# A change to a kernel

A Trainium2 kernel in Tile. Each change is traced through the code before it is run; then its result is given, and at the end why.

## The inputs

From the reference program:

~~~python
kernel_name = 'mk_sandwich_d1_jaxref_r4_4a7449'
_drawn_inputs = setup_inputs
def setup_inputs(seed: int=0):
    np.random.seed(seed)
    _w = jnp.asarray
    def _L0_attn_setup():
        import jax, jax.numpy as jnp
        import numpy as np
        import math
        HIDDEN = 512
        NUM_HEADS = 16
        HEAD_SIZE = HIDDEN // NUM_HEADS
        BATCH = 2
        SEQ = 512
        key = jax.random.key(seed)
        k_x, k_wq, k_bq, k_wo, k_bo = jax.random.split(key, 5)
        scale_in = 1.0 / math.sqrt(HIDDEN)
        return {'x': jax.random.normal(k_x, (BATCH, SEQ, HIDDEN), dtype=jnp.float32), 'Wqkv': jax.random.normal(k_wq, (HIDDEN, 3 * HIDDEN), dtype=jnp.float32) * scale_in, 'bqkv': jax.random.normal(k_bq, (3 * HIDDEN,), dtype=jnp.float32) * 0.01, 'Wo': jax.random.normal(k_wo, (HIDDEN, HIDDEN), dtype=jnp.float32) * scale_in, 'bo': jax.random.normal(k_bo, (HIDDEN,), dtype=jnp.float32) * 0.01}
    _L0_attn_in = _L0_attn_setup()
    def _L0_ffn_setup():
        import jax, jax.numpy as jnp
        import numpy as np
        ZERO_POINT = 128.0
        def _dequant(wq, scale):
            return (wq.astype(jnp.float32) - ZERO_POINT) * scale[:, None]
        key = jax.random.key(seed)
        ks = jax.random.split(key, 7)
        H, I = (512, 2048)
        B, S = (2, 512)
        hidden_state = jax.random.normal(ks[0], (B, S, H), dtype=jnp.float32)
        gate_w = jax.random.randint(ks[1], (I, H), 0, 64, dtype=jnp.int32)
        up_w = jax.random.randint(ks[2], (I, H), 0, 64, dtype=jnp.int32)
        down_w = jax.random.randint(ks[3], (H, I), 0, 64, dtype=jnp.int32)
        gate_scale = jax.random.uniform(ks[4], (I,), dtype=jnp.float32) * 0.02
        up_scale = jax.random.uniform(ks[5], (I,), dtype=jnp.float32) * 0.02
        down_scale = jax.random.uniform(ks[6], (H,), dtype=jnp.float32) * 0.02
        return {'hidden_state': hidden_state, 'gate_w': gate_w, 'gate_scale': gate_scale, 'up_w': up_w, 'up_scale': up_scale, 'down_w': down_w, 'down_scale': down_scale}
    _L0_ffn_in = _L0_ffn_setup()
    _d = {'L0_attn_x': _L0_attn_in['x'], 'L0_attn_Wqkv': _L0_attn_in['Wqkv'], 'L0_attn_bqkv': _L0_attn_in['bqkv'], 'L0_attn_Wo': _L0_attn_in['Wo'], 'L0_attn_bo': _L0_attn_in['bo'], 'L0_ffn_gate_w': _L0_ffn_in['gate_w'], 'L0_ffn_gate_scale': _L0_ffn_in['gate_scale'], 'L0_ffn_up_w': _L0_ffn_in['up_w'], 'L0_ffn_up_scale': _L0_ffn_in['up_scale'], 'L0_ffn_down_w': _L0_ffn_in['down_w'], 'L0_ffn_down_scale': _L0_ffn_in['down_scale']}
    _x0 = _d['L0_attn_x']
    _d['L0_attn_x'] = jax.random.normal(jax.random.fold_in(jax.random.key(seed), 1), (4, 1024, 512), dtype=_x0.dtype)
    del _x0
    return _d
def setup_inputs(seed=0):
    import zlib
    import numpy as np
    out = dict(_drawn_inputs(seed))
    spreads = {}
    factors = {}
    for name, (base, spread) in spreads.items():
        noise = np.random.default_rng([zlib.crc32(name.encode()), seed]).standard_normal(out[name].shape)
        drawn = base * np.exp(spread * noise) if base else spread * noise
        out[name] = jnp.asarray(drawn.astype(out[name].dtype))
    for name, factor in factors.items():
        out[name] = (out[name] * factor).astype(out[name].dtype)
    return out
~~~

## The kernel

This version passes the check below.

~~~python
import math
from contextlib import ExitStack
import concourse.bass as bass
import concourse.tile as tile
from concourse import mybir
from concourse.bass import ts
from concourse.masks import make_identity
from concourse._compat import with_exitstack
F32 = mybir.dt.float32
F32R = mybir.dt.float32r
BF16 = mybir.dt.bfloat16
I32 = mybir.dt.int32
AF = mybir.ActivationFunctionType
ALU = mybir.AluOpType
AX = mybir.AxisListType
P = 128
MASKED = -10000.0
ZERO_POINT = 128.0
EPS = 1e-5
EXACT = 4096.0 - ZERO_POINT
@with_exitstack
def tile_attn_ffn_sandwich(
    ctx: ExitStack,
    tc: tile.TileContext,
    x: bass.AP,
    wqkv: bass.AP,
    bqkv: bass.AP,
    wo: bass.AP,
    bo: bass.AP,
    gate_wt: bass.AP,
    gate_s: bass.AP,
    up_wt: bass.AP,
    up_s: bass.AP,
    down_wt: bass.AP,
    down_s: bass.AP,
    out: bass.AP,
):
    nc = tc.nc
    B, S, H = x.shape
    I = gate_wt.shape[1]
    HC = H // P
    D = 32
    HPB = P // D
    NJ = S // P
    NT = B * NJ
    IC = I // P
    GT = 4
    RSQ = 1.0 / math.sqrt(D)
    IB = 256
    pre = {}
    keep = ctx.enter_context(tc.tile_pool(name="keep", bufs=1))
    dram = ctx.enter_context(
        tc.tile_pool(name="between", bufs=1, space=bass.MemoryType.DRAM)
    )
    x2 = dram.tile([B, S, H], F32, tag="x2", name="x2")
    x3 = dram.tile([B, S, H], F32, tag="x3", name="x3")
    ident = keep.tile([P, P], F32, tag="ident", name="ident")
    make_identity(nc, ident)
    minus_half = keep.tile([P, 1], F32, tag="minus_half", name="minus_half")
    nc.gpsimd.memset(minus_half, -0.5)
    def mean_rstd(pool, tiles, name):
        n = len(tiles)
        mv = pool.tile([P, n, 2], F32, tag="mv", name=f"mv_{name}")
        for i, t in enumerate(tiles):
            st = pool.tile([P, 6], F32, tag="st", name=f"st_{name}_{i}")
            nc.vector.bn_stats(st, t)
            nc.vector.bn_aggr(mv[:, i, :], st)
        rs = pool.tile([P, n], F32, tag="rs", name=f"rs_{name}")
        nc.gpsimd.tensor_scalar_add(rs, mv[:, :, 1], EPS)
        nc.gpsimd.tensor_tensor(
            mv[:, :, 1], rs, minus_half.to_broadcast((P, n)), ALU.pow
        )
        return mv
    def normalized(dst, src, mv, i):
        nc.vector.tensor_scalar(
            dst, src, mv[:, i, 0:1], mv[:, i, 1:2], ALU.subtract, ALU.mult
        )
    def turned_load(dst, src):
        for k in range(4):
            nc.sync.dma_start(
                dst[k * 32 : (k + 1) * 32].rearrange("i c (a r) -> i c a r", r=32),
                src.rearrange("(a i) (c k r) -> k i c a r", i=32, k=4, r=32)[k],
            )
    def weight_blocks(k):
        return (
            gate_wt.rearrange("(c p) i -> p c i", p=P)[:, :, ts(k, IB)],
            up_wt.rearrange("(c p) i -> p c i", p=P)[:, :, ts(k, IB)],
            down_wt.rearrange("(k p) h -> p k h", p=P)[:, ts(k, IB // P), :],
        )
    with ExitStack() as actx:
        pctx = actx.enter_context(ExitStack())
        wproj = pctx.enter_context(tc.tile_pool(name="a_proj", bufs=1))
        pxn = pctx.enter_context(tc.tile_pool(name="a_xn", bufs=3))
        def right(name, bufs):
            return actx.enter_context(tc.tile_pool(name=name, bufs=bufs, side="right"))
        e1, e2, e3, p4 = right("a_e1", 1), right("a_e2", 2), right("a_e3", 3), right("a_4", 4)
        cpool = right("a_w", 1)
        p1, p2, p3 = right("a_1", 1), right("a_2", 2), right("a_3", 3)
        ppt = right("a_pt", 3)
        ps_st = actx.enter_context(
            tc.tile_pool(name="a_st", bufs=1, space=bass.MemoryType.PSUM)
        )
        ps_big = actx.enter_context(
            tc.tile_pool(name="a_big", bufs=2, space=bass.MemoryType.PSUM)
        )
        ps_acc = actx.enter_context(
            tc.tile_pool(name="a_acc", bufs=1, space=bass.MemoryType.PSUM)
        )
        ps_own = actx.enter_context(
            tc.tile_pool(name="a_own", bufs=1, space=bass.MemoryType.PSUM)
        )
        wsrc = wqkv.rearrange("(c p) n -> p c n", p=P)
        w_in = {}
        def load_w(hb, parts):
            for which in parts:
                t = wproj.tile([P, HC, P], F32, tag=f"w{which}{hb}", name=f"w{which}{hb}")
                o = which * H + hb * P
                nc.scalar.dma_start(t, wsrc[:, :, o : o + P])
                w_in[which, hb] = t
        wo_sb = cpool.tile([P, HC, H], F32, tag="wo", name="wo_sb")
        b_sb = cpool.tile([P, 3 * HC], F32, tag="b_in", name="b_sb")
        bo_sb = e1.tile([P, H], F32, tag="bo", name="bo_sb")
        nc.scalar.dma_start(b_sb, bqkv)
        load_w(0, range(2))
        rest = [lambda: load_w(0, [2])]
        for hb in range(1, HC):
            rest += [lambda hb=hb, k=k: load_w(hb, [k]) for k in range(3)]
        rest += [
            lambda: nc.scalar.dma_start(wo_sb, wo.rearrange("(c p) n -> p c n", p=P)),
            lambda: nc.scalar.dma_start(bo_sb, bo.to_broadcast((P, H))),
        ]
        bq_sb = cpool.tile([P, HC], F32, tag="bq", name="bq_sb")
        nc.vector.tensor_scalar_mul(bq_sb, b_sb[:, :HC], RSQ)
        ident_bf = cpool.tile([P, P], BF16, tag="ident_bf", name="ident_bf")
        nc.vector.tensor_copy(ident_bf, ident)
        bound = cpool.tile([P, P], F32, tag="bound", name="bound")
        nc.gpsimd.memset(bound, 3.0e38)
        nc.gpsimd.affine_select(
            out=bound, in_=bound, compare_op=ALU.is_ge, fill=MASKED, base=0,
            pattern=[[-1, P]], channel_multiplier=1,
        )
        zero = cpool.tile([P, 1], F32, tag="zero", name="zero")
        nc.gpsimd.memset(zero, 0.0)
        masked = cpool.tile([P, 1], F32, tag="masked", name="masked")
        nc.gpsimd.memset(masked, MASKED)
        ones = cpool.tile([P, D], F32, tag="ones", name="ones")
        nc.gpsimd.memset(ones, 1.0)
        ones_bf = cpool.tile([P, P], BF16, tag="ones_bf", name="ones_bf")
        nc.gpsimd.memset(ones_bf, 1.0)
        sel = cpool.tile([P, P], BF16, tag="sel", name="sel")
        nc.gpsimd.memset(sel, 0.0)
        for h in range(HPB):
            nc.gpsimd.memset(sel[h * D : h * D + 3, h * D : (h + 1) * D], 1.0)
        behind = e1.tile([P, S], F32, tag="behind", name="behind")
        nc.gpsimd.iota(
            behind, pattern=[[-1, S]], base=S - 1, channel_multiplier=0,
            allow_small_or_imprecise_dtypes=True,
        )
        vl = e1.tile([P, S + 1], F32, tag="vl", name="vl")
        nc.gpsimd.memset(vl[:, S : S + 1], 0.0)
        least = [
            cpool.tile([P, 4, HPB], F32, tag=f"least{g}", name=f"least{g}")
            for g in range(S // 512)
        ]
        for g, t in enumerate(least):
            nc.gpsimd.memset(t, -MASKED)
        nc.gpsimd.affine_select(
            out=least[-1], in_=least[-1], compare_op=ALU.is_gt, fill=3.0e38,
            base=4 * P - 1, pattern=[[-P, 4], [0, HPB]], channel_multiplier=-1,
        )
        left = cpool.tile([P, 4, HPB, D], F32, tag="left", name="left")
        nc.gpsimd.memset(left, 0.0)
        upper = left.bitcast(BF16)[:, :, :, 1::2]
        blocks = [
            src[r * P : (r + 1) * P, k * 512 : (k + 1) * 512]
            for src in (gate_wt, up_wt, down_wt)
            for r in range(src.shape[0] // P)
            for k in range(src.shape[1] // 512)
        ]
        fits = keep.tile([1, 1], I32, tag="fits", name="fits")
        greatest = keep.tile([P, len(blocks)], F32, tag="greatest", name="greatest")
        v_turned = dram.tile([B, HC, 2, P, 512], F32, tag="v_turned", name="v_turned")
        actx.enter_context(
            tc.manual_schedule(
                engines={
                    mybir.EngineType.PE, mybir.EngineType.Activation,
                    mybir.EngineType.DVE, mybir.EngineType.Pool, mybir.EngineType.SP,
                }
            )
        )
        G = S // 512
        steps = [(b, hb, g) for b in range(B) for hb in range(HC) for g in range(G)]
        at = {}
        n_periods = 0
        for step in steps:
            at[step] = n_periods
            n_periods += 4 * (step[2] + 1)
        direct = steps[-2:]
        WAIT = 1
        LEAD = 12
        state = {"p": -LEAD}
        begun = []
        def begin(ahead, f):
            begun.append((state["p"] + ahead, f))
        def begin_due():
            for t, f in [w for w in begun if w[0] <= state["p"]]:
                begun.remove((t, f))
                f()
        later = []
        def beside(shape, name, dtype=F32):
            state["banks"] = state.get("banks", 0) + 1
            first = state.get("first", False) and not state.get("last")
            state["first"] = False
            pool, tag = (ps_own, "own") if first else (ps_big, "big")
            return pool.tile(shape, dtype, tag=tag, name=name)
        def by_columns(out, pairs):
            for c, (lhsT, rhs) in enumerate(pairs):
                for k in range(P // D):
                    nc.tensor.matmul(
                        out[k * D : (k + 1) * D, :],
                        lhsT=lhsT[:, k * D : (k + 1) * D],
                        rhs=rhs,
                        start=(c == 0),
                        stop=(c == len(pairs) - 1),
                    )
        def maxima(step, jj, k, halves, alone=False):
            b, hb, g = step
            if ("nm", step) not in state:
                state["nm", step] = e3.tile(
                    [P, 2, 4, HPB], F32, tag="nm", name=f"nm_{b}_{hb}_{g}"
                )
            nm = state["nm", step]
            qT, kT = state["q", b, hb], state["k", b, hb]
            j = 4 * g + jj
            n = min((j + 1) * P - 512 * k, 512)
            for u in halves:
                pool, tag = (ps_st, "st") if alone and u else (ps_big, "big")
                sc = pool.tile(
                    [P, 2, 512], F32, tag=tag,
                    name=f"sc_{b}_{hb}_{j}_{k}_{u}",
                )
                for h in (2 * u, 2 * u + 1):
                    nc.tensor.matmul(
                        sc[:, h % 2, :n],
                        lhsT=qT[h * D : (h + 1) * D, ts(j, P)],
                        rhs=kT[h * D : (h + 1) * D, 512 * k : 512 * k + n],
                        start=True,
                        stop=True,
                    )
                if k == g:
                    nc.vector.tensor_tensor(
                        sc[:, :, n - P : n], sc[:, :, n - P : n],
                        bound.unsqueeze(1).to_broadcast((P, 2, P)), ALU.min,
                    )
                nc.vector.tensor_reduce(
                    nm[:, k, jj, 2 * u : 2 * u + 2], sc[:, :, :n], AX.X, ALU.max, negate=True
                )
        def shift_parts(step):
            g = step[2]
            nm = state["nm", step]
            m = nm[:, 0]
            if g:
                nc.vector.tensor_tensor(m, m, nm[:, 1], ALU.min)
            nc.vector.tensor_tensor(left[:, :, :, 0], m, least[g], ALU.min)
            for k in range(2):
                nc.vector.tensor_tensor(
                    left[:, :, :, k + 1], left[:, :, :, k], upper[:, :, :, k], ALU.subtract
                )
        def shift_rows(step):
            b, hb, g = step
            pm = beside([P, 4, P], f"pm_{b}_{hb}_{g}", BF16)
            for jj in range(4):
                nc.tensor.transpose(
                    pm[:, jj, :], upper[:, jj].rearrange("p h d -> p (h d)"), ident_bf
                )
            mT = p2.tile([P, 512], BF16, tag="mT", name=f"mT_{b}_{hb}_{g}")
            nc.scalar.copy(mT, pm.rearrange("p j n -> p (j n)"))
            state["mT", step] = mT
        def masked_part(step):
            b, hb, g = step
            mT = state["mT", step]
            pb = beside([P, 512], f"pb_{b}_{hb}_{g}")
            nc.tensor.matmul(pb, lhsT=sel, rhs=mT, start=True, stop=True)
            t1 = e2.tile([P, 512], F32, tag="t1", name=f"t1_{b}_{hb}_{g}")
            nc.scalar.activation(t1, pb, AF.Exp, bias=masked)
            t2 = e2.tile([P, 512], F32, tag="t2", name=f"t2_{b}_{hb}_{g}")
            def counts():
                if g == G - 1:
                    nc.gpsimd.memset(t1[:, 511:512], 0.0)
                nc.gpsimd.tensor_tensor(t2, behind[:, ts(g, 512)], t1, ALU.mult)
            def sums():
                nc.gpsimd.tensor_tensor(t1, t1, vl[:, 512 * g + 1 : 512 * g + 513], ALU.mult)
            def shared():
                sums()
                emitted["shared", step] = state["p"]
            later[:0] = (counts, shared)
            state["extra", step] = t1, t2
        def weights(step, c, halves):
            b, hb, g = step
            qT, kT, mT = state["q", b, hb], state["k", b, hb], state["mT", step]
            q0 = max(c * P, 512 * g)
            n = 512 * (g + 1) - q0
            st = {}
            for u in halves:
                pool, tag = (ps_big, "big") if u and len(halves) > 1 else (ps_st, "st")
                st[u] = pool.tile([P, 2, 512], F32, tag=tag, name=f"st_{b}_{hb}_{g}_{c}_{u}")
            heads = [h for u in halves for h in (2 * u, 2 * u + 1)]
            for h in heads:
                nc.tensor.matmul(
                    st[h // 2][:, h % 2, :n],
                    lhsT=ones_bf[h * D : h * D + 3, :],
                    rhs=mT[h * D : h * D + 3, 512 - n :],
                    start=True,
                    stop=False,
                )
            for h in heads:
                nc.tensor.matmul(
                    st[h // 2][:, h % 2, :n],
                    lhsT=kT[h * D : (h + 1) * D, ts(c, P)],
                    rhs=qT[h * D : (h + 1) * D, q0 : q0 + n],
                    start=False,
                    stop=True,
                )
            if ("pT", step, c) not in state:
                to_sum = c == 0
                state["pT", step, c] = (e2 if to_sum else ppt).tile(
                    [P, HPB, 512], F32, tag="sum" if to_sum else "pT", name=f"pT_{b}_{hb}_{g}_{c}"
                )
                if to_sum:
                    state["sum", step] = state["pT", step, c]
            for u in halves:
                pT = state["pT", step, c][:, 2 * u : 2 * u + 2, :]
                nc.scalar.activation(pT[:, :, :n], st[u][:, :, :n], AF.Exp)
                if c >= 4 * g:
                    nc.gpsimd.affine_select(
                        out=pT[:, :, :P], in_=pT[:, :, :P], compare_op=ALU.is_ge, fill=0.0,
                        base=0, pattern=[[0, 2], [1, P]], channel_multiplier=-1,
                    )
        def width(step, c):
            return 512 * (step[2] + 1) - max(c * P, 512 * step[2])
        def values(step, c):
            b, hb, g = step
            v, pT, n = state["vt", b, hb], state["pT", step, c], width(step, c)
            if c == 0:
                state["po"] = ps_acc.tile([P, 512], F32, tag="po", name=f"po_{b}_{hb}_{g}")
            if step in direct:
                if c == 0:
                    state["pd"] = ps_own.tile([P, 512], F32, tag="own", name=f"pd_{b}_{hb}_{g}")
                sums(state["pd"], pT, n, c == 0, c == 4 * g + 3)
            for h in range(HPB):
                nc.tensor.matmul(
                    state["po"][h * D : (h + 1) * D, 512 - n :],
                    lhsT=v[:, c, h * D : (h + 1) * D],
                    rhs=pT[:, h, :n],
                    start=(c == 0),
                    stop=(c == 4 * g + 3),
                )
        def sums(pd, pT, n, start=True, stop=True):
            for h in range(HPB):
                nc.tensor.matmul(
                    pd[h * D : (h + 1) * D, 512 - n :],
                    lhsT=ones,
                    rhs=pT[:, h, :n],
                    start=start,
                    stop=stop,
                )
        def add_up(step, c, wide):
            if c == 0 or c == 4 * step[2] + 3 or step in direct or wide != (c <= 4 * step[2]):
                return
            n = width(step, c)
            for k in range(0, HPB, 2):
                total, pT = (t[:, k : k + 2] for t in (state["sum", step], state["pT", step, c]))
                if wide:
                    nc.gpsimd.dma_start(total, pT, accum_op=ALU.add)
                else:
                    nc.gpsimd.tensor_tensor(
                        total[:, :, 512 - n :], total[:, :, 512 - n :], pT[:, :, :n], ALU.add
                    )
        def finish(step):
            b, hb, g = step
            if g == 0:
                state["o", b, hb] = (p2 if hb < HC - 1 else p1).tile(
                    [P, S], F32, tag=f"o{hb}", name=f"o_{b}_{hb}"
                )
            o = state["o", b, hb]
            t1, t2 = state.pop(("extra", step))
            assert ("shared", step) in emitted
            if step == steps[-1]:
                def quarter(k):
                    q, p, s = t1[:, ts(k, P)], o[:, ts(4 * g + k, P)], t2[:, ts(k, P)]
                    nc.vector.tensor_tensor(s, state["pd"][:, ts(k, P)], s, ALU.add)
                    nc.vector.reciprocal(s, s)
                    nc.vector.tensor_tensor(q, state["po"][:, ts(k, P)], q, ALU.add)
                    nc.vector.tensor_tensor(p, q, s, ALU.mult)
                quarter(0)
                for k in range(1, 4):
                    state["quarter", b, 4 * g + k - 1] = lambda k=k: quarter(k)
                return
            nc.vector.tensor_tensor(t1, state["po"], t1, ALU.add)
            state["quotients", step] = t1, t2
            if step in direct:
                quotients(step)
        def quotients(step):
            b, hb, g = step
            o = state["o", b, hb]
            t1, t2 = state.pop(("quotients", step))
            if step in direct:
                pd = state["pd"]
            else:
                pd = beside([P, 512], f"pd_{b}_{hb}_{g}")
                sums(pd, state.pop(("sum", step)), 512, True, False)
                sums(pd, state["pT", step, 4 * g + 3], P, False, True)
            nc.vector.tensor_tensor(t2, pd, t2, ALU.add)
            def divide(k):
                if k < 4:
                    nc.vector.reciprocal(t2[:, ts(k, P)], t2[:, ts(k, P)])
                if k > 0:
                    q = ts(k - 1, P)
                    nc.gpsimd.tensor_tensor(
                        o[:, ts(4 * g + k - 1, P)], t1[:, q], t2[:, q], ALU.mult
                    )
            for k in range(5):
                later.append(lambda k=k: divide(k))
        def ln_load(b, j):
            xr = e3.tile([P, H], F32, tag="xr", name=f"xr_{b}_{j}")
            nc.sync.dma_start(xr, x[b, j * P : (j + 1) * P, :])
            state["xr", b, j] = xr
        def ln_stats(b, j):
            state["mv", b, j] = mean_rstd(p4, [state["xr", b, j]], f"a{b}_{j}")
        def ln_norm(b, j):
            xn = e2.tile([P, H], F32, tag="xn", name=f"xn_{b}_{j}")
            normalized(xn, state.pop(("xr", b, j)), state.pop(("mv", b, j)), 0)
            state["xn", b, j] = xn
        def ln_turn(b, j):
            half, i = divmod(j, NJ // 2)
            if i == 0:
                state["xnT", b, half] = pxn.tile(
                    [P, HC, S // 2], F32, tag="xnT", name=f"xnT_{b}_{half}"
                )
            xn = state.pop(("xn", b, j))
            pt = beside([P, HC, P], f"xt_{b}_{j}")
            for c in range(HC):
                nc.tensor.transpose(pt[:, c, :], xn[:, ts(c, P)], ident)
            nc.scalar.copy(state["xnT", b, half][:, :, ts(i, P)], pt)
        def project(b, hb, which, q):
            xnT = state["xnT", b, q // 2]
            name = "qkv"[which], b, hb
            if name not in state:
                state[name] = (p3 if which < 2 else p1).tile(
                    [P, S], F32, tag=f"in{which}", name=f"in_{b}_{hb}_{which}"
                )
            pq = beside([P, 256], f"pq_{b}_{hb}_{which}_{q}")
            by_columns(
                pq, [(w_in[which, hb][:, c, :], xnT[:, c, ts(q % 2, 256)]) for c in range(HC)]
            )
            t = state[name][:, ts(q, 256)]
            if which == 0:
                nc.scalar.activation(t, pq, AF.Identity, bias=bq_sb[:, hb : hb + 1], scale=RSQ)
            else:
                bias = b_sb[:, which * HC + hb : which * HC + hb + 1]
                nc.scalar.activation(t, pq, AF.Identity, bias=bias)
        def turn_v(b, hb, half):
            if half == 0:
                state["vt", b, hb] = p2.tile([P, NJ, P], F32, tag="vt", name=f"vt_{b}_{hb}")
            vt = state["vt", b, hb][:, 4 * half : 4 * half + 4, :]
            nc.vector.transpose(
                vt, state["v", b, hb][:, ts(half, 512)].rearrange("p (c n) -> p c n", n=P)
            )
            kept = v_turned[b, hb, half]
            def back():
                for k in range(4):
                    nc.sync.dma_start(
                        vt[k * D : (k + 1) * D].rearrange("i c (h d) -> i c h d", d=D),
                        kept.rearrange("(h i) (c k d) -> k i c h d", i=D, k=4, d=D)[k],
                    )
            begin(1, lambda: nc.sync.dma_start(kept.rearrange("p (c n) -> p c n", n=P), vt))
            begin(2, back)
        def later_v(b, hb):
            nc.vector.tensor_tensor_scan(
                vl[:, S - 1 :: -1], state.pop(("v", b, hb))[:, ::-1],
                zero.to_broadcast((P, S)), 0.0, ALU.add, ALU.add,
            )
        def project_out(b, j, half):
            if half == 0:
                state.pop("keep_rows", lambda: None)()
                xo = e2.tile([P, H], F32, tag="xo", name=f"xo_{b}_{j}")
                nc.sync.dma_start(xo, x[b, j * P : (j + 1) * P, :])
                state["y"] = e2.tile([P, H], F32, tag="y", name=f"y_{b}_{j}"), xo
            y, xo = state["y"]
            py = beside([P, 256], f"py_{b}_{j}_{half}")
            by_columns(
                py, [(state["o", b, c][:, ts(j, P)], wo_sb[:, c, ts(half, 256)]) for c in range(HC)]
            )
            nc.vector.tensor_tensor(y[:, ts(half, 256)], py, bo_sb[:, ts(half, 256)], ALU.add)
            if half == 0 and ("quarter", b, j) in state:
                state.pop(("quarter", b, j))()
            if half == 1:
                if ("ymv", b, j - 1) in state:
                    store_out(b, j - 1)
                state["rows at", b, j] = state["p"]
                state["ymv", b, j] = mean_rstd(p4, [y], f"o{b}_{j}"), y, xo
        def store_out(b, j):
            mv, y, xo = state.pop(("ymv", b, j))
            normalized(y, y, mv, 0)
            nc.gpsimd.tensor_tensor(xo, xo, y, ALU.add)
            def keep_rows():
                if state.pop(("kept", b, j), None):
                    nc.sync.dma_start(x2[b, j * P : (j + 1) * P, :], xo)
            state["kept", b, j] = True
            state["keep_rows"] = keep_rows
            if state["p"] < n_periods - 2:
                begin(1, keep_rows)
            else:
                keep_rows()
        def look_load(n):
            if n < len(blocks):
                state["look", n] = e1.tile([P, 512], I32, tag="look", name=f"look_{n}")
                nc.sync.dma_start(state["look", n], blocks[n])
        def look(n):
            nc.vector.tensor_reduce(
                greatest[:, n : n + 1], state.pop(("look", n)), AX.X, ALU.max,
                apply_absolute_value=True,
            )
            begin(1, lambda: look_load(n + 1))
        def load_raw(k, what, place):
            shape = [P, IB // P, H] if what == "d" else [P, HC, IB]
            t = pre["stage"].tile(shape, I32, tag=f"raw_{place}", name=f"raw_{what}{k}")
            nc.sync.dma_start(t, weight_blocks(k)["gud".index(what)])
            return t
        def ffn_begin():
            pctx.close()
            pool = ctx.enter_context(tc.tile_pool(name="pre", bufs=1))
            tiles = {
                "gs": [P, IC], "us": [P, IC], "ds": [P, H], "rows": [P, GT, H],
                "hi": [P, HC, GT * P], "lo": [P, HC, GT * P],
                "g": [P, HC, IB], "u": [P, HC, IB], "d": [P, IB // P, H],
            }
            for k, shape in tiles.items():
                dtype = F32 if k in ("gs", "us", "ds", "rows") else F32R
                pre[k] = pool.tile(shape, dtype, tag=f"pre_{k}", name=f"pre_{k}")
            pre["stage"] = ctx.enter_context(tc.tile_pool(name="pre_raw", bufs=1))
            for i in range(GT):
                nc.sync.dma_start(pre["rows"][:, i, :], x2[0, i * P : (i + 1) * P, :])
            pre["raw"] = [load_raw(0, "g", 0), load_raw(0, "u", 1)]
            nc.sync.dma_start(pre["gs"], gate_s)
            nc.sync.dma_start(pre["us"], up_s)
            nc.sync.dma_start(pre["ds"], down_s.to_broadcast((P, H)))
        def ffn_stage(i):
            if i < GT:
                state["mv2", i] = mean_rstd(p4, [pre["rows"][:, i, :]], f"f{i}")
            if i > 1:
                xn = state.pop(("xn2", i - 2))
                pt = beside([P, HC, P], f"xt2_{i - 2}")
                for c in range(HC):
                    nc.tensor.transpose(pt[:, c, :], xn[:, ts(c, P)], ident)
                hi, lo = (pre[k][:, :, ts(i - 2, P)] for k in ("hi", "lo"))
                nc.scalar.copy(hi, pt)
                nc.vector.tensor_tensor(lo, pt, hi, ALU.subtract)
            if 0 < i <= GT:
                xn = e2.tile([P, H], F32, tag="xn", name=f"xn2_{i - 1}")
                normalized(xn, pre["rows"][:, i - 1, :], state.pop(("mv2", i - 1)), 0)
                state["xn2", i - 1] = xn
            if i < 3:
                k = "gud"[i]
                nc.vector.tensor_scalar_add(pre[k], pre["raw"].pop(0), -ZERO_POINT)
                pre["raw"].append(load_raw(*((0, "d", 0), (1, "u", 1), (1, "g", 0))[i]))
            if i == 3:
                pre["raw"].reverse()
        def check_weights():
            pf = beside([P, P], "pf")
            most = p4.tile([P, 1], F32, tag="most", name="most")
            nc.vector.tensor_reduce(most, greatest, AX.X, ALU.max)
            nc.tensor.transpose(pf[:1, :], most, ident)
            top = p4.tile([1, 1], F32, tag="top", name="top")
            nc.vector.tensor_reduce(top, pf[:1, :], AX.X, ALU.max)
            nc.vector.tensor_scalar(fits, top, EXACT, None, ALU.is_le)
        FULL = 1.75
        lanes = {k: [] for k in ("qk", "v", "out")}
        whole = {k: [] for k in ("rows", "ln", "turn", "scan")}
        emitted = {}
        def put(lane, cost, due, ready, f, *args):
            lane.append((cost, due, ready, f, args))
        def count(what):
            emitted[what] = emitted.get(what, 0) + 1
        def in_piece(b, hb, which, q):
            project(b, hb, which, q)
            count(("v" if which == 2 else "qk", b, hb))
        def ln_stage(b, j):
            if j < NJ:
                ln_load(b, j)
            if 0 <= j - 1 < NJ:
                ln_stats(b, j - 1)
            if 0 <= j - 2 < NJ:
                ln_norm(b, j - 2)
            if 0 <= j - 3 < NJ:
                ln_turn(b, j - 3)
            count(("ln", b))
        def normed(b, q):
            return emitted.get(("ln", b), 0) >= NJ // 2 * (q // 2 + 1) + 3
        def turn_piece(b, hb, half):
            turn_v(b, hb, half)
            if half:
                free = emitted.get(("shared", steps[steps.index((b, hb, 0)) - 1]), -99) + 2
                put(whole["scan"], 0, at[b, hb, 0] - 1, lambda p: p >= free, later_v, b, hb)
        NQ = S // 256
        for b in range(B):
            here, after = at[b, 0, 0], at[b, 0, 0] + n_periods // B
            for j in range(NJ + 3):
                put(whole["ln"], 0, here - 24,
                    lambda p, b=b, j=j, t=here - 46: p >= t and (
                        j - 3 < NJ // 2 or b == 0 or emitted.get(("v", b - 1, HC - 1), 0) >= 2
                    ),
                    ln_stage, b, j)
            for hb in range(HC):
                i = at[b, hb, 0]
                for q in range(NQ):
                    for which in range(2):
                        put(lanes["qk"], FULL, i - LEAD - 1 + (4 if q >= NQ // 2 else 0),
                            lambda p, b=b, i=i, q=q: p >= i - 24 and normed(b, q),
                            in_piece, b, hb, which, q)
                early = 2 if (b, hb) == (B - 1, HC - 1) else 0
                for q in range(NQ):
                    put(lanes["v"], FULL, i - 5 - 2 * early,
                        lambda p, b=b, i=i - early, q=q: p >= i - 11 and normed(b, q),
                        in_piece, b, hb, 2, q)
                for half in range(2):
                    put(whole["turn"], 0, i - 2,
                        lambda p, b=b, hb=hb, half=half, n=NQ // 2 * (half + 1):
                            emitted.get(("v", b, hb), 0) >= n
                            and (not half or at[b, hb, 0] == 0
                                 or ("shared", steps[steps.index((b, hb, 0)) - 1]) in emitted),
                        turn_piece, b, hb, half)
            for j in range(NJ):
                for half in range(2):
                    due = after + 39
                    put(lanes["out"], FULL, min(due, n_periods - 1 if j < 4 else n_periods + 9),
                        lambda p, t=after - 4 + WAIT if j < 4 else after + 4 + WAIT: p >= t,
                        project_out, b, j, half)
            put(lanes["out"], 0.1, due + 1,
                lambda p, b=b: state.get(("rows at", b, NJ - 1), p) < p, store_out, b, NJ - 1)
        def heads(of, p):
            return sorted(
                (lane[0][1], k) for k, lane in of.items() if lane and lane[0][2](p)
            )
        def piece(lane):
            cost, due, ready, f, args = lane.pop(0)
            f(*args)
            return cost
        spare = [0.0]
        def rate(p):
            may = sorted(w[:2][::-1] for lane in lanes.values() for w in lane if w[2](p))
            got = total = 0.0
            for due, cost in may:
                total += cost
                got = max(got, total / max(due + 1 - p, 1))
            if p < at[1, 0, 0] - 4:
                return got
            left = sum(w[0] for lane in lanes.values() for w in lane if w[1] < n_periods)
            return max(got, left / max(n_periods - p, 1))
        def fill(p, most):
            while most > 0:
                ahead = heads(lanes, p)
                if not ahead:
                    spare[0] = min(spare[0], FULL)
                    return
                due, k = ahead[0]
                if spare[0] < lanes[k][0][0] / 2 and due > p:
                    return
                spare[0] -= piece(lanes[k])
                state["filled"] = p
                most -= 1
        def fill_whole(p):
            ahead = sorted(heads(whole, p), key=lambda h: h[1] not in ("rows", "scan"))
            banks = state.get("banks", 0)
            if ahead:
                piece(whole[ahead[0][1]])
            return state.get("banks", 0) > banks
        while emitted.get(("ln", 0)) != NJ + 3:
            piece(whole["ln"])
            if emitted["ln", 0] >= NJ:
                rest.pop(0)()
            turned = emitted["ln", 0] - 3
            if turned > 0 and turned % 2 == 0:
                for _ in range(2):
                    piece(lanes["qk"])
        assert emitted["qk", 0, 0] == 2 * NQ
        units = []
        for step in steps:
            g = step[2]
            units += [(step, jj, 0) for jj in range(4) if g]
            units += [(step, jj, g) for jj in (3, 2, 1, 0)]
        tiles = [(step, c) for step in steps for c in range(4 * (step[2] + 1))]
        ends = {at[step] + 4 * (step[2] + 1) + WAIT: step for step in steps[:-2]}
        looks = iter(range(len(blocks)))
        look_load(0)
        for p in range(-LEAD, n_periods + 1):
            unit = units[p + LEAD] if p + LEAD < len(units) else None
            now = tiles[p] if 0 <= p < n_periods else None
            before = tiles[p - 1] if p >= 1 else None
            spare[0] = max(spare[0], -FULL / 2) + rate(p)
            if rest:
                rest.pop(0)()
            state["last"] = bool(before) and before[0] in direct
            state["p"] = p
            begin_due()
            if before:
                add_up(*before, wide=True)
            for u in range(2):
                state["first"] = True
                if now and (unit or u == 0):
                    weights(*now, [u] if unit else range(2))
                if unit and now:
                    maxima(*unit, [1 - u])
                elif unit and u == 0:
                    maxima(*unit, range(2), alone=True)
                if before and u == 1:
                    add_up(*before, wide=False)
                if later:
                    later.pop(0)()
                if u == 1 and p in ends:
                    quotients(ends[p])
                if u == 0:
                    narrow = unit and now and now[1] - 4 * now[0][2] > 1
                    if before and not narrow:
                        values(*before)
                        if before[1] == 4 * before[0][2] + 3:
                            finish(before[0])
                    if not fill_whole(p) and (
                        not now or now[1] - 4 * now[0][2] > 1 or spare[0] > 1.5 * FULL
                    ):
                        fill(p, 1)
                if narrow and u == (state.get("filled") == p):
                    values(*before)
                    narrow = False
            if unit and unit[1:] == (0, unit[0][2]):
                shift_parts(unit[0])
                put(whole["rows"], 0, p, lambda q, p=p: q > p + 1, shift_rows, unit[0])
            if now and now[1] == 1:
                put(whole["rows"], 0, p + 1, lambda q, p=p: q > p, masked_part, now[0])
            if p < 0 and state.get("filled") != p:
                spare[0] = max(spare[0], FULL / 2)
            if unit and now and now[1] - 4 * now[0][2] > 1 and state.get("filled") != p:
                spare[0] = max(spare[0], FULL / 2)
            fill(p, 9)
            if p >= 0 and p % 3 == 0:
                n = next(looks, None)
                if n is not None:
                    look(n)
            if p > at[B - 1, HC - 1, 0] - LEAD and not pre and not (lanes["qk"] or lanes["v"]):
                ffn_begin()
                for i in range(GT + 2):
                    put(whole["ln"], 0, n_periods, lambda q, t=p + 3 + i: q >= t, ffn_stage, i)
                put(whole["ln"], 0, n_periods, lambda q: True, check_weights)
        for k in ("rows", "ln", "turn", "scan"):
            assert not whole[k], (k, len(whole[k]))
        while later:
            later.pop(0)()
        assert next(looks, None) is None and pre
        state["p"] = n_periods + 9
        begin_due()
        while lanes["out"]:
            piece(lanes["out"])
        assert not begun
        assert not any(lanes.values()), lanes
    def ffn(exact):
        MM = F32R if exact else F32
        with ExitStack() as fctx:
            fctx.enter_context(
                tc.manual_schedule(
                    engines={
                        mybir.EngineType.PE, mybir.EngineType.Activation,
                        mybir.EngineType.DVE, mybir.EngineType.Pool,
                    }
                )
            )
            def pool(name, bufs, **kw):
                return fctx.enter_context(
                    tc.tile_pool(name=name, bufs=bufs, reuse_waits="tile", **kw)
                )
            wpool = pool("f_w", 1)
            p1 = pool("f_1", 1)
            p3 = pool("f_3", 3)
            p2 = pool("f_2", 2)
            p4 = pool("f_4", 4)
            spool = pool("f_stage", 3)
            e1 = pool("f_e", 1)
            ps_acc = pool("f_acc", 1, space=bass.MemoryType.PSUM)
            ps_gu = pool("f_gu", 4, space=bass.MemoryType.PSUM)
            gs_sb, us_sb, ds_sb = pre["gs"], pre["us"], pre["ds"]
            gw, uw, dw = [], [], []
            def load_blocks(k):
                shapes = [P, HC, IB], [P, HC, IB], [P, IB // P, H]
                given = (pre["raw"] if k == 1 else [None] * 2) + [None]
                for blocks, what, src, shape, raw in zip(
                    (gw, uw, dw), "gud", weight_blocks(k), shapes, given
                ):
                    if raw is None:
                        raw = spool.tile(shape, I32, tag="raw", name=f"raw_{what}{k}")
                        nc.sync.dma_start(raw, src)
                    w = wpool.tile(shape, MM, tag=f"{what}{k}", name=f"{what}{k}")
                    nc.vector.tensor_scalar_add(w, raw, -ZERO_POINT)
                    blocks.append(w)
            rows, means, xns, normed = {}, {}, {}, {}
            def load_rows(t0):
                b, j = divmod(t0, NJ)
                t = pre["rows"]
                if t0 // GT % 2:
                    t = p1.tile([P, GT, H], F32, tag="x2", name=f"x2_{t0}")
                rows[t0] = [t[:, i, :] for i in range(GT)]
                for i, row in enumerate(rows[t0]):
                    nc.sync.dma_start(row, x2[b, (j + i) * P : (j + i + 1) * P, :])
            def layernorm_means(t0, tiles):
                mv = mean_rstd(p4, [rows[t0][i] for i in tiles], f"f{t0 + tiles[0]}")
                for k, i in enumerate(tiles):
                    means[t0 + i] = mv, k
            def layernorm_tile(t0, i):
                if i == 0:
                    if exact and t0 // GT % 2 == 0:
                        normed[t0] = [pre["hi"], pre["lo"]]
                    else:
                        normed[t0] = [
                            (p1 if exact else p2).tile(
                                [P, HC, GT * P], MM, tag=f"xnT2{k}", name=f"xnT2{k}_{t0}"
                            )
                            for k in range(1 + exact)
                        ]
                xn = p2.tile([P, H], F32, tag="xn2", name=f"xn2_{t0 + i}")
                normalized(xn, rows[t0][i], *means[t0 + i])
                b, j = divmod(t0 + i, NJ)
                kept = x3[b, j * P : (j + 1) * P, :]
                nc.sync.dma_start(kept, xn)
                xr = p2.tile([P, HC, P], F32, tag="xr2", name=f"xr2_{t0 + i}")
                turned_load(xr, kept)
                xns[t0 + i] = xr
            def layernorm_turn(t0, i):
                xr = xns.pop(t0 + i)
                pt = e1.tile([P, HC, P], F32, tag="pt2", name=f"xt2_{t0 + i}")
                nc.vector.transpose(pt, xr)
                parts = [t[:, :, ts(i, P)] for t in normed[t0]]
                nc.scalar.copy(parts[0], pt)
                if exact:
                    nc.vector.tensor_tensor(parts[1], pt, parts[0], ALU.subtract)
            def gate_up(t0, i):
                pg = ps_gu.tile([P, 512], F32, tag="gu", name=f"pg_{t0}_{i}")
                pu = ps_gu.tile([P, 512], F32, tag="gu", name=f"pu_{t0}_{i}")
                xnT = normed[t0]
                for dst, w in ((pg, gw), (pu, uw)):
                    for c in range(HC):
                        for k, part in enumerate(xnT):
                            nc.tensor.matmul(
                                dst,
                                lhsT=w[i * P // IB][:, c, ts(i % (IB // P), P)],
                                rhs=part[:, c, :],
                                start=(c == 0 and k == 0),
                                stop=(c == HC - 1 and k == len(xnT) - 1),
                            )
                s = p2.tile([P, 512], F32, tag="s", name=f"s_{t0}_{i}")
                nc.scalar.activation(s, pg, AF.Silu, scale=gs_sb[:, i : i + 1])
                h = (p2 if exact else p3).tile([P, 512], F32, tag="h", name=f"h_{t0}_{i}")
                nc.vector.scalar_tensor_tensor(
                    h, pu, us_sb[:, i : i + 1], s, ALU.mult, ALU.mult
                )
                if not exact:
                    return [h]
                parts = [
                    p3.tile([P, 512], F32R, tag=f"h{k}", name=f"h{k}_{t0}_{i}")
                    for k in range(2)
                ]
                nc.scalar.copy(parts[0], h)
                nc.vector.tensor_tensor(parts[1], h, parts[0], ALU.subtract)
                return parts
            acc = {}
            def down(t0, i, h, tiles=range(GT)):
                if i == 0:
                    acc[t0] = [
                        ps_acc.tile([P, H], F32, tag=f"acc{t}", name=f"acc_{t0}_{t}")
                        for t in range(GT)
                    ]
                for t in tiles:
                    for k, part in enumerate(h):
                        nc.tensor.matmul(
                            acc[t0][t],
                            lhsT=part[:, ts(t, P)],
                            rhs=dw[i * P // IB][:, i % (IB // P), :],
                            start=(i == 0 and k == 0),
                            stop=(i == IC - 1 and k == len(h) - 1),
                        )
            def empty(t0, i):
                if i == 0:
                    out_y[t0] = e1.tile([P, GT, H], F32, tag="y2", name=f"y2_{t0}"), {}
                nc.vector.tensor_tensor(out_y[t0][0][:, i, :], acc[t0][i], ds_sb, ALU.mult)
            def measure(t0, i):
                y, mv = out_y[t0]
                mv[i] = mean_rstd(p4, [y[:, i, :]], f"y{t0 + i}")
            def store(t0, i, last=False):
                y, mv = out_y[t0]
                b, j = divmod(t0 + i, NJ)
                normalized(y[:, i, :], y[:, i, :], mv[i], 0)
                add = nc.vector if last else nc.gpsimd
                add.tensor_tensor(y[:, i, :], y[:, i, :], rows[t0][i], ALU.add)
                nc.sync.dma_start(out[b, j * P : (j + 1) * P, :], y[:, i, :])
            out_y = {}
            if exact:
                for blocks, k in (gw, "g"), (uw, "u"), (dw, "d"):
                    blocks.append(pre[k])
                rows[0] = [pre["rows"][:, i, :] for i in range(GT)]
                normed[0] = [pre["hi"], pre["lo"]]
            else:
                load_rows(0)
                layernorm_means(0, range(GT))
                for i in range(GT):
                    layernorm_tile(0, i)
                    layernorm_turn(0, i)
                load_blocks(0)
            kept = []
            for t0 in range(0, NT, GT):
                for i in range(IC):
                    kept.append((t0, i, gate_up(t0, i)))
                    if t0 == 0 and i % 2 == 0 and i < IC - 2:
                        load_blocks(i // 2 + 1)
                    was, nxt = t0 - GT, t0 + GT
                    if was >= 0 and 1 <= i <= 2:
                        for t in (2 * i - 2, 2 * i - 1):
                            measure(was, t)
                    if was >= 0 and 2 <= i <= 5:
                        store(was, i - 2)
                    if nxt < NT and i == 5:
                        load_rows(nxt)
                    if nxt < NT and i == 7:
                        layernorm_means(nxt, range(GT))
                    if nxt < NT and 0 <= i - 10 < GT:
                        layernorm_turn(nxt, i - 10)
                    if nxt < NT and 0 <= i - 8 < GT:
                        layernorm_tile(nxt, i - 8)
                    if len(kept) > 1 and (nxt < NT or i < IC - 2):
                        done = kept.pop(0)
                        down(*done)
                        if done[1] == IC - 1:
                            for t in range(GT):
                                empty(done[0], t)
            t0 = NT - GT
            for t in range(GT + 1):
                if t < GT:
                    for step in kept[:-1]:
                        down(*step, [t])
                if t > 0:
                    down(*kept[-1], [t - 1])
                    if t > 1:
                        empty(t0, t - 2)
                        measure(t0, t - 2)
                    if t > 2:
                        store(t0, t - 3)
            empty(t0, GT - 1)
            measure(t0, GT - 1)
            store(t0, GT - 2, last=True)
            store(t0, GT - 1, last=True)
    all_fit = nc.values_load(fits, min_val=0, max_val=1)
    with tc.If(all_fit == 1) as branch:
        ffn(True)
    with branch.Else():
        ffn(False)
def kernel(**inputs):
    import numpy as np
    import concourse.bacc as bacc
    from concourse.bass_utils import run_bass_kernel_spmd
    a = {k: np.asarray(v) for k, v in inputs.items()}
    x = a["L0_attn_x"]
    columns = lambda v: np.ascontiguousarray(v.reshape(-1, P).T)
    row = lambda v: np.ascontiguousarray(v.reshape(1, -1))
    given = {
        "x": x,
        "wqkv": a["L0_attn_Wqkv"],
        "bqkv": columns(a["L0_attn_bqkv"]),
        "wo": a["L0_attn_Wo"],
        "bo": row(a["L0_attn_bo"]),
        "gate_wt": np.ascontiguousarray(a["L0_ffn_gate_w"].T),
        "gate_s": columns(a["L0_ffn_gate_scale"]),
        "up_wt": np.ascontiguousarray(a["L0_ffn_up_w"].T),
        "up_s": columns(a["L0_ffn_up_scale"]),
        "down_wt": np.ascontiguousarray(a["L0_ffn_down_w"].T),
        "down_s": row(a["L0_ffn_down_scale"]),
    }
    nc = bacc.Bacc("TRN2", target_bir_lowering=False, num_devices=1)
    arrays, args = {}, []
    for name, v in given.items():
        v = np.ascontiguousarray(v)
        arrays[f"in_{name}"] = v
        args.append(
            nc.dram_tensor(f"in_{name}", v.shape, mybir.dt.from_np(v.dtype), kind="ExternalInput").ap()
        )
    args.append(nc.dram_tensor("out_0", x.shape, F32, kind="ExternalOutput").ap())
    with tile.TileContext(nc) as tc:
        tile_attn_ffn_sandwich(tc, *args)
    r = run_bass_kernel_spmd(nc, [arrays], core_ids=[0])
    return r.results[0]["out_0"]
~~~

## The check

Each version is built for the chip and then run in the instruction-level simulator with its race detector on. The run must end, and the outputs must be finite and agree with the reference within bounds. A version can fail by a data race, a semaphore race, a deadlock, NaN or inf, wrong values, a read of memory that it has not written, or a refusal by the build. The simulator fills memory that was never written with NaN and refuses most reads of bytes that still belong to an earlier tile. Tile gives a tile its slot at its first write; tiles of one tag take their slots in the order in which the code first writes them, while other ready work may be reordered; a deadlock over slots is found when the kernel is built. The race detector takes semaphore waits and drains, with what follows from them, as order. Queue order serves between TensorE's matmuls and transposes, except in the row-tile case below; on another engine it does not order a compute instruction's write after an earlier compute instruction's read, whatever the distance. It also counts as data races, when nothing orders them, two engines on one PSUM bank and 32-partition quadrant, reads included; two matmuls from different row tiles of one tiling mode into one bank and quadrant; and two Pool instructions in which different Q7 cores both read or both write the same 16 partitions, the cores being counted from each operand's start partition. A wait on an engine's compute instruction covers its earlier compute instructions. Most reads of SBUF or PSUM bytes last written under another tensor's name are refused, padding included.

## Change 1, to the kernel above

~~~diff
--- before.py
+++ after.py
@@ -476,10 +476,17 @@
             begin(1, lambda: nc.sync.dma_start(kept.rearrange("p (c n) -> p c n", n=P), vt))
             begin(2, back)
         def later_v(b, hb):
-            nc.vector.tensor_tensor_scan(
-                vl[:, S - 1 :: -1], state.pop(("v", b, hb))[:, ::-1],
-                zero.to_broadcast((P, S)), 0.0, ALU.add, ALU.add,
-            )
+            v, n = state.pop(("v", b, hb)), S // 4
+            def part(k):
+                a, e = k * n, (k + 1) * n
+                nc.vector.tensor_tensor_scan(
+                    vl[:, e - 1 : (a - 1 if a else None) : -1],
+                    v[:, e - 1 : (a - 1 if a else None) : -1],
+                    zero.to_broadcast((P, n)), vl[:, e : e + 1] if k < 3 else 0.0,
+                    ALU.add, ALU.add,
+                )
+            for k in (3, 2, 1, 0):
+                later.append(lambda k=k: part(k))
         def project_out(b, j, half):
             if half == 0:
                 state.pop("keep_rows", lambda: None)()
@@ -491,14 +498,27 @@
             by_columns(
                 py, [(state["o", b, c][:, ts(j, P)], wo_sb[:, c, ts(half, 256)]) for c in range(HC)]
             )
-            nc.vector.tensor_tensor(y[:, ts(half, 256)], py, bo_sb[:, ts(half, 256)], ALU.add)
+            if b < B - 1:
+                nc.scalar.copy(y[:, ts(half, 256)], py)
+                if half == 0 and ("sums", b, j - 1) in state:
+                    rows_stats(b, j - 1)
+            else:
+                nc.vector.tensor_tensor(y[:, ts(half, 256)], py, bo_sb[:, ts(half, 256)], ALU.add)
             if half == 0 and ("quarter", b, j) in state:
                 state.pop(("quarter", b, j))()
             if half == 1:
                 if ("ymv", b, j - 1) in state:
                     store_out(b, j - 1)
                 state["rows at", b, j] = state["p"]
-                state["ymv", b, j] = mean_rstd(p4, [y], f"o{b}_{j}"), y, xo
+                if b < B - 1:
+                    nc.gpsimd.tensor_tensor(y, y, bo_sb, ALU.add)
+                    state["sums", b, j] = y, xo
+                else:
+                    state["ymv", b, j] = mean_rstd(p4, [y], f"o{b}_{j}"), y, xo
+        def rows_stats(b, j):
+            y, xo = state.pop(("sums", b, j))
+            state["ymv", b, j] = mean_rstd(p4, [y], f"o{b}_{j}"), y, xo
+            state["rows at", b, j] = state["p"]
         def store_out(b, j):
             mv, y, xo = state.pop(("ymv", b, j))
             normalized(y, y, mv, 0)
@@ -636,6 +656,9 @@
                     put(lanes["out"], FULL, min(due, n_periods - 1 if j < 4 else n_periods + 9),
                         lambda p, t=after - 4 + WAIT if j < 4 else after + 4 + WAIT: p >= t,
                         project_out, b, j, half)
+            if b < B - 1:
+                put(lanes["out"], 0.1, due + 1,
+                    lambda p, b=b: state.get(("rows at", b, NJ - 1), p) < p, rows_stats, b, NJ - 1)
             put(lanes["out"], 0.1, due + 1,
                 lambda p, b=b: state.get(("rows at", b, NJ - 1), p) < p, store_out, b, NJ - 1)
         def heads(of, p):
~~~

### Trace

**1. Hunks in order.**
- `later_v`: one reverse scan over 1024 columns becomes four scans of 256, queued on `later`. It touches `vl` (e1, one buffer) and the `v` tile (tag `in2`, p1, one buffer). The carry is `vl[:, e:e+1]`.
- `project_out`, first part: for b < 3, ACT copies `py` (PSUM) into a half of `y`. At half 0 it calls `rows_stats(b, j-1)`.
- `project_out`, second part: for b < 3, Pool adds `bo_sb` to `y`, and `("sums", b, j)` replaces `("ymv", b, j)`.
- `rows_stats`: makes `mv` (p4) and sets `ymv` and `rows at`.
- New lane entry `rows_stats(b, 7)` ahead of `store_out(b, 7)`.

**2. Constants.** x is (4, 1024, 512): B=4, S=1024, HC=4, G=2, NJ=8, NQ=4. A head block takes 4+8=12 periods, so `n_periods` is 192. Offsets below count from at[b,hb,0].

**3. Scan indices.** n=256.
- k=3: a=768, e=1024, columns 1023 down to 768 (stop 767), initial 0.0.
- k=2: columns 767..512, initial `vl[:, 768:769]`, the last element that part 3 wrote.
- k=1: columns 511..256, initial `vl[:, 512:513]`.
- k=0: columns 255..0 with stop `None`, initial `vl[:, 256:257]`.

All 1024 columns are covered once. The carry is the fp32 stored state, so the sums equal the former ones. `zero.to_broadcast((P, n))` matches 256. The carry is a [P,1] fp32 pointer in SBUF. The Trainium skill's Vector page speaks of `tensor_tensor_scan` with a pointer scalar, and all operands here start at partition 0, so neither the quadrant refusal nor the hang condition applies.

**4. Carry dependency.** The same page warns that a [P,1] value used as the next op's scalar is read stale without a semaphore. Part k reads bytes that part k+1 wrote, both through the tile `vl`, so Tile records the read-after-write and places the wait. Reverse case: the next block's part k+1 overwrites a carry column that the earlier part k read on DVE. Between them, Pool's `t1, t1, vl[...]` product reads `vl` after the earlier parts, and the new write waits for that read. The order is therefore carried by semaphores.

**5. Can `sums` be emitted ahead of the queued parts?** `later[:0] = (counts, shared)` goes to the front, so parts still queued would be overtaken and old `vl` used. `masked_part` of g=1 becomes ready at +6. Its u=0 pop comes before `fill_whole`, so `counts` pops at +6 u1 and `shared` at +7 u0, and `free` is +9. The g=0 divides are appended at +5 u1:
- d0 pops at +6 u0, then `counts` and `shared`.
- d1 at +7 u1, d2 and d3 at +8, d4 at +9 u0.

The scan piece runs at +9 after that pop. Part 3 pops at +9 u1, parts 2 and 1 at +10, part 0 at +11 u0. The next block's `masked_part` comes at +14. Three periods separate them.

**6. Can the scan piece start late?** It needs `turn_piece` half 1, which needs four `v` pieces. Those have due +7 and `fill(p, 9)` empties every due piece, so v is complete by +7 at the latest. In that worst case the turns go at +8 and +9, the scan at +10, and part 0 at +12 u0, still before +14. `rows` pieces sit at +1, +2, +5, +6. The last four `ln` pieces of the next batch have an earlier due than the turn of hb=3, but they become ready once two `v` pieces of hb=3 are out, normally before +7. The v lane's due precedes that of the next qk pieces, and v is ready at +1. For block (0,0), `free` is -97; v is due at -5, and pops run at two a period before period 0. No overtaking arises on the usual course.

**7. The single `in2` buffer.** The next block's v project, which first writes the new tile, is ready at +1 of the following cycle, long after part 0. The exception is (3,3) with `early=2`: ready at 180-13=167. The scan of (3,2) has `free`=156+9=165, and its parts pop at 165 u1, 166 u0, 166 u1, 167 u0. In period 167, `later.pop(0)()` stands before `fill(p, 1)`, so the last read is emitted before a v write can be. This is tight: a one-period slip would reverse it if v were the lane head. The v pieces of (3,2) are ready at 157 and lead the lanes with due 163. No batch follows to supply `ln` pieces, and rows use only 157, 158, 161 and 162. The scan at 165 is thus unobstructed.

**8. Are divides held back?** The g=1 divides are appended at +13 u1, after part 0 has popped. Reads of `o` for j >= 4 start at after+5, and d4 pops at after+5 u0 ahead of `fill`, as in the former order. The g=0 divides finish before the parts enter.

**9. Row output, b < 3.** j=0 half 0: no `("sums", b, -1)`. Half 1: Pool adds the bias and `sums` 0 is set. j=1 half 0: `rows_stats(b, 0)` sets `ymv` 0. Half 1: `store_out(b, 0)`. A middle j repeats this. j=7 leaves `sums` 7, taken by the lane entry once `rows at` < p. `rows_stats` then rewrites `rows at` to p, so `store_out(b, 7)` comes a period later. The FIFO lane keeps batch b+1 behind both. No key is missed or left over.

**10. Slots.** `y` and `xo` have two buffers. Writing y_j reuses y_{j-2}, whose `store_out` was emitted in j-1 half 1. `keep_rows` is still popped first for `xo`. `mv` of a row now lives for less time than before, in four buffers.

**11. Engines and banks.** ACT reading fp32 PSUM and writing SBUF is allowed. `py` is one tile, its matmuls precede the copy by a Tile wait, and its next user waits for that copy. Pool's add has all three operands in SBUF. Both halves of `y` are written by ACT before the add, and `bn_stats` on DVE follows it in emission. Every new wait points back to something emitted earlier, so no cycle forms. The bias addition has the same fp32 operands as before.

**12. Weighing.** The riskiest access is `vl` in the Pool product and, beside it, the `in2` slot at period 167. The first is closed by `free = ... + 2` with two pops a period, the second by `later.pop(0)()` standing ahead of `fill(p, 1)`. What remains is the exact course of `rate` and `spare`, not simulated period by period, and the builder's handling of the negative-step slice with a stop. A pass is expected.

Verdict before the run: it passes the check (chance of passing: 83 in 100).

### Result

The version deadlocked.

~~~text
DeadlockException: Deadlock detected!
Tile look_15_3298 (needed by I-3299, InstDMACopy from kernel.py::538) is waiting for a slot of tag 'look' of pool 'a_e1' (bufs=1); all of that tag's slots are held by look_14_3129.
Tile in_1_0_2_3162 (needed by I-3180, InstActivation from kernel.py::461) is waiting for a slot of tag 'in2' of pool 'a_1' (bufs=1); all of that tag's slots are held by in_0_3_2_2444.
Tile pm_1_0_0_3198 (needed by I-3199, InstMatmult from kernel.py::273) is waiting for a slot of tag 'own' of pool 'a_own' (bufs=1); all of that tag's slots are held by pq_1_0_2_0_3163.
If the tiles on a line above must be live at the same time, raise bufs= for their tag or give some of them another tag.
  line 1015, in kernel: with tile.TileContext(nc) as tc:
~~~

## Trying a fix

The `in2` line is the root: `in_1_0_2`, first written by the v projection of (1,0), waits for `in_0_3_2`, whose scan parts are emitted later. Four `ln` pieces precede the turns of (0,3), so its scan piece most likely runs at 38, not 33; periods 31-34 go to `ln`, 35-36 to turns, 37 to `rows`. `later.append` then puts the parts behind divides, and `counts`, `shared` overtake them. The projection comes at 40, before part 0; `pq_1_0_2_0` keeps `own` from `pm_1_0_0`, and `look_15` is likely stuck behind. `sums` would also read old `vl`. A repair must emit a late scan before both users. Queueing is safe up to three periods ahead of the block; later, emitting the parts at once restores the old position. The same test covers (1,3) and (2,3).

~~~diff
--- before.py
+++ after.py
@@ -487,5 +487,8 @@
                 )
             for k in (3, 2, 1, 0):
-                later.append(lambda k=k: part(k))
+                if state["p"] > at[b, hb, 0] - 3:
+                    part(k)
+                else:
+                    later.append(lambda k=k: part(k))
         def project_out(b, j, half):
             if half == 0:
~~~

A scan at `at - 3` or earlier has its four parts out by `at - 1` in the first half, ahead of the earliest next v projection, (3,3) at 167 included. A later scan now emits all parts where the old single scan stood, before `shared` and the new `in2` tile. Order of the carries stays 3, 2, 1, 0. The remaining risk is a fault hidden so far in the `rows_stats` half of the change or in the scan slices; its keys and slots recount cleanly. Chance of passing: 86 in 100.

The patched version passed the check.

The pass bears out that the late scan had to come before the next `in2` write. It does not show the periods that the cause states flatly, such as "The projection comes at 40", or that the overtaking by `shared` occurred; both are recounted. The patch cures the fault, untried on a chip. It gives up the spreading of late scans, whose four parts now come together. `later[:0]` in `masked_part` still goes ahead of anything queued. `rows_stats` was not tested alone.

## Why change 1 failed

In the manual schedule, an instruction keeps its place in its engine's order, and one that has to wait holds up everything behind it on that engine; a write that needs a tag's single slot must therefore come after the last read of the tile that holds it wherever that read, on the same engine or through work on other engines, would be held up behind the write. The rule comes from the code and the message. Before the change, `later_v` emitted the whole scan in its own `fill_whole` piece, so no queue stood between that piece and the read.

On a chip. The build stops while the instructions are being ordered, so no program exists and nothing reaches a chip.

The trace in hindsight. Step 7 called the next `v` write "long after part 0", and step 8 said the g=1 divides come "after part 0 has popped". Both took a scan at +9 for every block.

Step 6 saw the batch turn but closed it with "normally before +7". There, `ln_stage` pieces j=7 to 10 wait for two `v` pieces of (0,3). Their due is 48-24=24, ahead of the turn's 36-2=34, and `fill_whole` takes one piece a period. Step 6's worst case, turns at +8 and +9, left these four out.

On the course that the try recounts, `masked_part` of (0,3,0), ready at 38, is taken at 39. Step 5's "Three periods separate them", step 6's "No overtaking" and step 12's claim that `free` closes the `vl` risk then fail as well, though the build stopped before any value could show it. The next `v` is ready at 48-11=37, so the printed numbers showed the margin gone.

Step 11's claim that every new wait points backward was therefore false. Step 12 admitted that `rate` and `spare` were not followed, yet still relied on the usual course.

To carry over. When a read of a single-slot tile is moved onto a deferred queue under a manual order, find its latest pop, including what already waits in the queue and the pieces that compete at a batch turn. Compare that with the emission of the slot's next first write.
